# A change to a kernel

A Trainium2 kernel in raw Bass. Each change is traced through the code before it is run; then its result is given, and at the end why.

## The inputs

From the reference program:

~~~python
kernel_name = 'mk_seq_postln_d1_jaxref_r8_bf8921'
_drawn_inputs = setup_inputs
def setup_inputs(seed: int=0):
    np.random.seed(seed)
    _w = jnp.asarray
    def _L0_attn_setup():
        import jax, jax.numpy as jnp
        import numpy as np
        DIM = 128
        HEADS = 16
        DIM_HEAD = 64
        key = jax.random.key(seed)
        ks = jax.random.split(key, 6)
        inner = HEADS * DIM_HEAD
        s = lambda fan_in: 1.0 / np.sqrt(fan_in)
        return {'x': jax.random.normal(ks[0], (4, 512, DIM), dtype=jnp.float32), 'W_qkv': jax.random.normal(ks[1], (DIM, inner * 3), dtype=jnp.float32) * s(DIM), 'W_f': jax.random.normal(ks[2], (DIM_HEAD, DIM_HEAD), dtype=jnp.float32) * s(DIM_HEAD), 'b_f': jax.random.normal(ks[3], (DIM_HEAD,), dtype=jnp.float32) * 0.01, 'W_out': jax.random.normal(ks[4], (inner, DIM), dtype=jnp.float32) * s(inner), 'b_out': jax.random.normal(ks[5], (DIM,), dtype=jnp.float32) * 0.01}
    _L0_attn_in = _L0_attn_setup()
    def _L0_ffn_setup():
        import jax, jax.numpy as jnp
        import numpy as np
        NUM_EXPERTS = 8
        TOP_K = 2
        key = jax.random.key(seed)
        ks = jax.random.split(key, 6)
        B, S, D, F = (2, 256, 128, 512)
        E = NUM_EXPERTS
        sd = 1.0 / np.sqrt(D)
        sf = 1.0 / np.sqrt(F)
        return {'x': jax.random.normal(ks[0], (B, S, D), dtype=jnp.float32), 'gate_w': jax.random.normal(ks[1], (E, D), dtype=jnp.float32) * sd, 'w1': jax.random.uniform(ks[2], (F, E, D), dtype=jnp.float32, minval=-sd, maxval=sd), 'b1': jax.random.uniform(ks[3], (E, F), dtype=jnp.float32, minval=-sd, maxval=sd), 'w2': jax.random.uniform(ks[4], (D, E, F), dtype=jnp.float32, minval=-sf, maxval=sf), 'b2': jax.random.uniform(ks[5], (E, D), dtype=jnp.float32, minval=-sf, maxval=sf)}
    _L0_ffn_in = _L0_ffn_setup()
    _d = {'L0_attn_x': _L0_attn_in['x'], 'L0_attn_W_qkv': _L0_attn_in['W_qkv'], 'L0_attn_W_f': _L0_attn_in['W_f'], 'L0_attn_b_f': _L0_attn_in['b_f'], 'L0_attn_W_out': _L0_attn_in['W_out'], 'L0_attn_b_out': _L0_attn_in['b_out'], 'L0_ffn_gate_w': _L0_ffn_in['gate_w'], 'L0_ffn_w1': _L0_ffn_in['w1'], 'L0_ffn_b1': _L0_ffn_in['b1'], 'L0_ffn_w2': _L0_ffn_in['w2'], 'L0_ffn_b2': _L0_ffn_in['b2']}
    _x0 = _d['L0_attn_x']
    _d['L0_attn_x'] = jax.random.normal(jax.random.fold_in(jax.random.key(seed), 1), (8, 512, 128), dtype=_x0.dtype)
    del _x0
    return _d
def setup_inputs(seed=0):
    import zlib
    import numpy as np
    out = dict(_drawn_inputs(seed))
    spreads = {}
    factors = {'L0_attn_b_f': 8.0, 'L0_attn_b_out': 4.464, 'L0_ffn_b1': 7.025, 'L0_ffn_b2': 4.959}
    for name, (base, spread) in spreads.items():
        noise = np.random.default_rng([zlib.crc32(name.encode()), seed]).standard_normal(out[name].shape)
        drawn = base * np.exp(spread * noise) if base else spread * noise
        out[name] = jnp.asarray(drawn.astype(out[name].dtype))
    for name, factor in factors.items():
        out[name] = (out[name] * factor).astype(out[name].dtype)
    return out
~~~

## The kernel

This version passes the check below. Parts that the changes do not touch are left out, as marked.

~~~python
from contextlib import ExitStack
import numpy as np
import concourse.bass as bass
from concourse import mybir
ALU = mybir.AluOpType
ACT = mybir.ActivationFunctionType
AX_X = mybir.AxisListType.X
F32 = mybir.dt.float32
F32R = mybir.dt.float32r
BF16 = mybir.dt.bfloat16
I32 = mybir.dt.int32
U32 = mybir.dt.uint32
ds = bass.ds
P = 128
D = 128
B, S = 8, 512
N = B * S
TILES = S // P
H, DH = 16, 64
HD = H * DH
CH = HD // P
E, F = 8, 512
FC = F // P
TOPK = 2
BLK = 256
NBLK = (N * TOPK + E * (BLK - 1)) // BLK
REGION = N + BLK
ROW = D + 4
FILL = 4
XS_ROWS = E * REGION + 1024
NOWHERE = E * REGION
LN_EPS = 1e-5
NORM_EPS = 1e-6
RSQRT_SEED = float(0x5F3759DF)
SLOTS = 6
PARTS_AT = (0, 4, 6)
W1_ROW = F + FC
_C = {}
_at = 0
for _name, _n in (("ident", P), ("tri", P), ("ones", P), ("mask", CH * H), ("iota", E), ("dest", TILES * TOPK),
                  ("first", E), ("block", NBLK), ("step", E * 16), ("upto", E * E),
                  ("sel", CH * P)):
    _C[_name] = (_at, _at + _n)
    _at += _n
C_COLS = _at
C_KEPT = _C["sel"][0]
def shape_constants():
    c = np.zeros((P, C_COLS), np.float32)
    def put(name, value):
        lo, hi = _C[name]
        value = np.asarray(value, np.float32).reshape(-1, hi - lo)
        c[:len(value) if len(value) > 1 else P, lo:hi] = value
    p = np.arange(P)
    put("ident", np.eye(P))
    put("tri", p[:, None] < p[None, :])
    put("ones", np.ones((P, P)))
    put("mask", (p[:, None, None] // DH + 2 * np.arange(CH)[None, :, None] == np.arange(H)[None, None, :]))
    put("iota", np.arange(E)[None])
    put("dest", p[:, None, None] + P * np.arange(TILES)[None, :, None] + N * np.arange(TOPK)[None, None, :])
    put("first", (REGION * np.arange(E))[None])
    put("sel", (p[:, None, None] % H == 2 * np.arange(CH)[None, :, None] + p[None, None, :] // DH)
        & np.isin(p // H, PARTS_AT)[:, None, None])
    put("block", np.arange(NBLK)[None])
    put("step", np.broadcast_to(BLK * np.arange(16)[None, :], (E, 16)).reshape(1, -1))
    put("upto", (np.arange(E)[None, :] <= np.arange(E)[:, None]).reshape(1, -1))
    return c
def program(nc, x, xT, wqkvT, wf, bf, wout, bout, gwT, w1, w2, b2, consts, out):
    ctx = ExitStack()
    with ctx:
        def sb(name, shape, dt=F32):
            return ctx.enter_context(nc.sbuf_tensor(name, shape, dt))
        def pb(name, shape, dt=F32):
            return ctx.enter_context(nc.psum_tensor(name, shape, dt))
        def sem(name):
            return ctx.enter_context(nc.semaphore(name))
        xs = nc.dram_tensor("expert_rows", [XS_ROWS, ROW], F32, kind="Internal").ap()
        ys = nc.dram_tensor("expert_results", [TOPK * N, D], F32, kind="Internal").ap()
        b2p = nc.dram_tensor("b2_parts", [3, S + E * D], BF16, kind="Internal").ap()
        cst = sb("cst", [P, C_KEPT])
        def con(name, rows=P):
            lo, hi = _C[name]
            return cst[0:rows, lo:hi]
        x_raw = sb("x_raw", [P, B * TILES, D])
        xT_raw = sb("xT_raw", [P, N + S])
        x1 = sb("x1", [P, B * TILES, D])
        wq_hi, wq_lo = sb("wq_hi", [P, HD], F32R), sb("wq_lo", [P, HD], F32R)
        wk_hi, wk_lo = sb("wk_hi", [P, HD], F32R), sb("wk_lo", [P, HD], F32R)
        vo_hi, vo_lo = sb("vo_hi", [P, H * D], F32R), sb("vo_lo", [P, H * D], F32R)
        xT_hi, xT_lo = sb("xT_hi", [P, S], F32R), sb("xT_lo", [P, S], F32R)
# ... lines 90 to 134 left out
        wqkvT_sb = q_act[:, :, :].rearrange("p c s -> p (c s)")[:, 0:3 * HD].rearrange("p (c d) -> p c d", d=D)
        q_space = q_act[:, :, :].rearrange("p c s -> p (c s)")
        sel_f = q_space[:, 3 * HD:3 * HD + CH * P]
        woutd = x1[:, 0:2 * CH, :].rearrange("p (c a) d -> p c a d", a=2)
        bias_raw = x1[0:1, 2 * CH:2 * CH + (S + E * D) // D, :].rearrange("p c d -> p (c d)")
        zT = qn[:, 3, :]
        krow = qn[0:1, 1:3, :].rearrange("p a s -> p (a s)")
        bias_row = [t.bitcast(BF16)[:, 0:S + E * D] for t in (
            krow[:, :], ksd[0:1, :, :, :].rearrange("p c r h -> p (c r h)"), rn[0:1, :, :].rearrange("p a s -> p (a s)"))]
        past = krow[:, 0:2 * NBLK * E].rearrange("p (a n e) -> p a n e", a=2, e=E)
        b2_row = [zT[0:3, :].bitcast(BF16)[:, u * D:(u + 1) * D] for u in range(SLOTS)]
        hT = [q_space[:, v * FC * BLK:(v + 1) * FC * BLK].rearrange("p (c s) -> p c s", c=FC) for v in range(2)]
        yrow = [q_space[:, 2 * FC * BLK + 2 * u * D:2 * FC * BLK + 2 * (u + 1) * D].rearrange("p (c d) -> p c d", d=D) for u in range(SLOTS)]
        w1_raw = [xT_raw[:, u * W1_ROW:(u + 1) * W1_ROW] for u in range(SLOTS)]
        xrow = [rows[:, u, :, :] for u in range(TILES)] + [
            x_raw[:, FC * SLOTS:, :].rearrange("p c d -> p (c d)")[:, u * 2 * ROW:(u + 1) * 2 * ROW].rearrange("p (c d) -> p c d", d=ROW)
            for u in range(SLOTS - TILES)]
        w2_raw = [x_raw[:, FC * u:FC * u + FC, :] for u in range(SLOTS)]
        ya = x_raw
        yb = xT_raw[:, 0:N].rearrange("p (t d) -> p t d", d=D)
        def diagonal(g, half):
            cs = g[:, half * CH // 2:(half + 1) * CH // 2, :, :, :].rearrange("p c a b d -> p c (a b) d")
            return cs[:, :, 0:4:3, :]
        psA = pb("psA", [P, 2, 1024])
# ... lines 159 to 170 left out
        in_c, in_fold, in_x0, in_x, in_small, in_bias = (sem(n) for n in ("in_c", "in_fold", "in_x0", "in_x", "in_small", "in_bias"))
        cleared, zero_ready, filled, b2_stored, bf_in = (sem(n) for n in ("cleared", "zero_ready", "filled", "b2_stored", "bf_in"))
        cast, bias_step, fold_pe, fold_hi, fold_lo, mean_pe, gwc_ready = (
            sem(n) for n in ("cast", "bias_step", "fold_pe", "fold_hi", "fold_lo", "mean_pe", "gwc_ready"))
        xT_h, xT_l, x_h, x_l = (sem(n) for n in ("xT_h", "xT_l", "x_h", "x_l"))
        k_pe, k_h, k_l, q_pe, q_done, g_pe, g_h, g_l, m_pe, m_h, m_l = (
            sem(n) for n in ("k_pe", "k_h", "k_l", "q_pe", "q_done", "g_pe", "g_h", "g_l", "m_pe", "m_h", "m_l"))
        ks_pe, krow_done, ksT_pe, ks_done, n_pe, n_step, bc_pe, qn_done, qn_h, qn_l, o_pe, zT_done = (
            sem(n) for n in ("ks_pe", "krow_done", "ksT_pe", "ks_done", "n_pe", "n_step", "bc_pe", "qn_done", "qn_h", "qn_l", "o_pe", "zT_done"))
        z_pe, l_pe, c_pe, st_step, ln_step, x1_done, route, exp_done, scattered, table = (
            sem(n) for n in ("z_pe", "l_pe", "c_pe", "st_step", "ln_step", "x1_done", "route", "exp_done", "scattered", "table"))
        e_x, e_w, e_v, e_out = ([sem(f"{n}{u}") for u in range(SLOTS)] for n in ("e_x", "e_w", "e_v", "e_out"))
        e_T, e_Th, e_Tl, e_wh, e_wl, e_up, e_gelu, e_down, e_y0, e_y = (
            sem(n) for n in ("e_T", "e_Th", "e_Tl", "e_wh", "e_wl", "e_up", "e_gelu", "e_down", "e_y0", "e_y"))
        in_sel, g_cleared, tab_step, qn_lp = sem("in_sel"), sem("g_cleared"), sem("tab_step"), sem("qn_lp")
        f_in, f_sum, f_out = ([sem(f"{n}{u}") for u in range(4)] for n in ("f_in", "f_sum", "f_out"))
        f_z, f_stats, f_ln, f_norm = (sem(n) for n in ("f_z", "f_stats", "f_ln", "f_norm"))
        N_STEPS, LN_STEPS, ST_STEPS, ROUTE_STEPS = 7, 15, 2 * TILES, 24
        TOP_AT, HOT_AT = 10, 13
        class Steps:
            def __init__(self, eng, which, done):
                self.eng, self.which, self.n = eng, which, done
            def __call__(self, ins):
                ins.then_inc(self.which, 1)
                self.n = self.n + 1
            def wait(self):
                self.eng.wait_ge(self.which, self.n)
        def wait_alone(eng, which, value):
            eng.wait_ge(which, value)
            eng.nop(nofuse=True)
        def batches(eng, body):
            body(0, False, True)
            body(1, True, True)
            with eng.Fori(2, B) as b:
                body(b, True, True)
            body(B, True, False)
        def blocks(eng, body):
            for u in range(SLOTS):
                body(u, u, 0)
            with eng.Fori(1, NBLK // SLOTS) as i:
                for u in range(SLOTS):
                    body(SLOTS * i + u, u, i)
            for u in range(NBLK % SLOTS):
                body(NBLK // SLOTS * SLOTS + u, u, NBLK // SLOTS)
        def earlier(n, u, i, back):
            return n - back, (u - back) % SLOTS, i - (u < back)
        last_blocks = [(n, n % SLOTS, n // SLOTS) for n in (NBLK - 2, NBLK - 1)]
        def later(n, least):
            return not isinstance(n, int) or n >= least
        def groups(body):
            for h in range(2):
                for j in range(4):
                    body(h, j, 4 * h + j)
        block = ctx.enter_context(nc.Block())
        @block.sync
        def _(sp):
            sp.wait_ge(cleared, 2)
            sp.dma_start(wqkvT_sb, wqkvT.rearrange("(c p) d -> p c d", p=P)).then_inc(in_fold, 16)
            for r in (0, DH):
                sp.dma_start(wfd[r:r + DH, r:r + DH], wf).then_inc(in_fold, 16)
            wout_v = wout.rearrange("(c a p) n -> a p c n", a=2, p=DH)
            for a in range(2):
                sp.dma_start(woutd[DH * a:DH * a + DH, :, a, :], wout_v[a]).then_inc(in_fold, 16)
            x_v = x.rearrange("(t p) d -> p t d", p=P)
            sp.dma_start(xT_raw[:, 0:S], xT[:, 0:S]).then_inc(in_x0, 16)
            sp.dma_start(x_raw[:, 0:TILES, :], x_v[:, 0:TILES, :]).then_inc(in_x0, 16)
            sp.dma_start(xT_raw[:, S:N], xT[:, S:]).then_inc(in_x, 16)
            sp.dma_start(x_raw[:, TILES:, :], x_v[:, TILES:, :]).then_inc(in_x, 16)
            sp.wait_ge(zero_ready, 2)
            sp.wait_ge(bf_in, 48)
            sp.dma_start(xs.rearrange("(p r f) c -> p r (f c)", p=P, f=FILL),
                         zeros[:, :, :].rearrange("p f c -> p (f c)")[:, None, :]
                         .broadcast_to([P, XS_ROWS // P // FILL, FILL * ROW])).then_inc(filled, 16)
            sp.wait_ge(b2_stored, 48)
            sp.wait_ge(table, 2)
            def load_weights(n, u):
                expert = sp.value_load(tabi[0:1, 0, ds(n, 1)], min_val=0, max_val=E - 1)
                sp.dma_start(w1_raw[u], w1[ds(expert, 1), :, :].rearrange("a p n -> (a p) n")).then_inc(e_w[u], 16)
                sp.dma_start(w2_raw[u][:, :, :], w2[ds(expert, 1), :, :].rearrange("a p (c n) -> (a p) c n", c=FC)).then_inc(e_v[u], 16)
                sp.dma_start(b2_row[u][:, :], b2p[:, ds(expert * D + S, D)]).then_inc(e_v[u], 16)
            def load_rows(n, u):
                first = sp.value_load(tabi[0:1, 1, ds(n, 1)], min_val=0, max_val=NOWHERE)
                sp.dma_start(xrow[u], xs[ds(first, BLK), :].rearrange("(c p) d -> p c d", p=P)).then_inc(e_x[u], 16)
            for u in range(SLOTS):
                load_weights(u, u)
            sp.wait_ge(scattered, 16 * TILES * TOPK * B)
            for u in range(SLOTS):
                load_rows(u, u)
            def load(n, u, i):
                if isinstance(n, int) and n < SLOTS:
                    return
                wait_alone(sp, e_down, n - SLOTS + 1)
                load_weights(n, u)
                wait_alone(sp, e_y, n - SLOTS + 1)
                wait_alone(sp, e_out[u], 32 * i)
                load_rows(n, u)
            blocks(sp, load)
            for u in range(SLOTS):
                sp.wait_ge(e_out[u], 32 * ((NBLK - u + SLOTS - 1) // SLOTS))
            ya_v = ys[0:N, :].rearrange("(t p) d -> p t d", p=P)
            yb_v = ys[N:2 * N, :].rearrange("(t p) d -> p t d", p=P)
            def fetch(h, j, g):
                at = slice(g * TILES, (g + 1) * TILES)
                if h:
                    sp.wait_ge(f_sum[j], h)
                sp.dma_start(ya[:, at, :], ya_v[:, at, :]).then_inc(f_in[j], 16)
                sp.dma_start(yb[:, at, :], yb_v[:, at, :]).then_inc(f_in[j], 16)
            groups(fetch)
        @block.gpsimd
        def _(pool):
            pool.memset(wfd[:, :], 0.0).then_inc(cleared, 1)
            pool.memset(x1[:, 0:2 * CH, :], 0.0).then_inc(cleared, 1)
            pool.memset(xT_raw[:, N:], 0.0)
            for g in (g_hi, g_lo):
                pool.memset(g[:, :, :, :, :].rearrange("p c a b d -> p (c a b d)").bitcast(F32), 0.0).then_inc(g_cleared, 1)
            def low(out_, full_, hi_):
                return pool.tensor_tensor(out_, full_, hi_.bitcast(F32), ALU.subtract)
            def scatter(b, prev, cur):
                if prev:
                    for c in range(1, CH, 2):
                        pool.wait_ge(qn_h, CH * (b - 1) + c + 1)
                        low(qn_lo[:, c % 2, :], qn[:, c % 4, :], qn_hi[:, c % 2, :]).then_inc(qn_lp, 1)
                if cur:
                    pool.wait_ge(x_h, b + 1)
                    low(x_lo[:, :, :], x_raw[:, ds(b * TILES, TILES), :], x_hi[:, :, :]).then_inc(x_l, 1)
                    pool.wait_ge(xT_h, b + 2)
                    low(xT_lo[:, :], xT_raw[:, ds((b + 1) * S, S)], xT_hi[:, :]).then_inc(xT_l, 1)
                if not prev:
                    return
                if isinstance(b, int) and b == 1:
                    pool.wait_ge(filled, 16)
                wait_alone(pool, route, ROUTE_STEPS * b)
                for j in range(TILES):
                    for k in range(TOPK):
                        pool.indirect_dma_start(xs, bass.IndirectOffsetOnAxis(ap=pos[:, j, k:k + 1], axis=0),
                                                rows[:, j, k, :], None).then_inc(scattered, 16)
            pool.wait_ge(xT_h, 1)
            low(xT_lo[:, :], xT_raw[:, 0:S], xT_hi[:, :]).then_inc(xT_l, 1)
            batches(pool, scatter)
            def store(n, u, i):
                wait_alone(pool, e_y, n + 1)
                for c in range(2):
                    pool.indirect_dma_start(ys, bass.IndirectOffsetOnAxis(ap=xrow[u][:, c, D:D + 1].bitcast(I32), axis=0),
                                            yrow[u][:, c, :], None, bounds_check=TOPK * N - 1, oob_is_err=False).then_inc(e_out[u], 16)
            blocks(pool, store)
            def add(h, j, g):
                at = slice(g * TILES, (g + 1) * TILES)
                pool.wait_ge(f_in[j], 32 * (h + 1))
                pool.tensor_tensor(ya[:, at, :], ya[:, at, :], yb[:, at, :], ALU.add).then_inc(f_sum[j], 1)
            groups(add)
        @block.tensor
        def _(pe):
            mm = pe.matmul
            def three(outp, a_hi, a_lo, b_hi, b_lo, start=True, stop=True):
                mm(outp, a_hi, b_hi, start=start, stop=False)
                mm(outp, a_hi, b_lo, start=False, stop=False)
                return mm(outp, a_lo, b_hi, start=False, stop=stop)
            pe.wait_ge(in_fold, 80)
            for part in range(2):
                for c in range(CH):
                    last = mm(psA[:, part, c * P:(c + 1) * P], wqkvT_sb[:, part * CH + c, :], wfd[:, :], start=True, stop=True)
                last.then_inc(fold_pe, 1)
            for half in range(2):
                pe.wait_ge(fold_lo, half + 1)
                for c in range(CH // 2):
                    cc = half * CH // 2 + c
                    last = mm(psA[:, half, c * 256:(c + 1) * 256], wqkvT_sb[:, 2 * CH + cc, :], woutd[:, cc, :, :], start=True, stop=True)
                last.then_inc(fold_pe, 1)
            pe.wait_ge(in_c, 16)
# ... lines 340 to 344 left out
            pe.wait_ge(fold_lo, 4)
            def attention(b, prev, cur):
                def spread(c):
                    if c == 0:
                        pe.wait_ge(n_step, N_STEPS * b)
                        pe.wait_ge(g_l, 2 * b)
                    if c >= 2:
                        pe.wait_ge(qn_done, CH * (b - 1) + c - 1)
                    mm(psG[:, c % 2, :], sel_b[:, c, :], rT[:, :], start=True, stop=True).then_inc(bc_pe, 1)
                def output(c):
                    if c == 0:
                        pe.wait_ge(m_l, 2 * b)
                        pe.wait_ge(route, ROUTE_STEPS * (b - 1))
                    pe.wait_ge(qn_lp if c % 2 else qn_l, CH // 2 * (b - 1) + c // 2 + 1)
                    three(psO[:, :], m_hi[:, c, :], m_lo[:, c, :], qn_hi[:, c % 2, :], qn_lo[:, c % 2, :],
                          start=c == 0, stop=c == CH - 1).then_inc(o_pe, 1)
# ... lines 361 to 388 left out
                def logits():
                    pe.wait_ge(zT_done, b)
                    for j in range(TILES):
                        last = mm(psS_l[:, j, :], zT[:, j * P:(j + 1) * P], gwc[:, :], start=True, stop=True)
                    last.then_inc(l_pe, 1)
                    for j in range(TILES):
                        last = pe.transpose(psO_z[:, j, :], zT[:, j * P:(j + 1) * P], con("ident"))
                    last.then_inc(z_pe, 1)
                def ranks():
                    pe.wait_ge(x1_done, TILES * b)
                    pe.wait_ge(route, ROUTE_STEPS * (b - 1) + HOT_AT)
                    mm(psO_c[:, :, :], tri_b[:, :], hot_sum[:, :, :], start=True, stop=False)
                    for j in range(TILES):
                        last = mm(psO_c[:, j + 1:, :], ones_b[:, :], hot_sum[:, j:j + 1, :].broadcast_to([P, TILES - j, E]),
                                  start=False, stop=j == TILES - 1)
                    last.then_inc(c_pe, 1)
                def sums():
                    pe.wait_ge(q_done, CH // 2 * b + 1)
                    pe.wait_ge(k_l, TILES * (b + 1))
                    for h in range(2):
                        cols = slice(h * 512, (h + 1) * 512)
                        for t in range(TILES):
                            mm(psA_k[:, cols], ones_r[:, :], k_hi[:, t, cols], start=t == 0, stop=False)
                            last = mm(psA_k[:, cols], ones_r[:, :], k_lo[:, t, cols], start=False, stop=t == TILES - 1)
                    last.then_inc(ks_pe, 1)
                def turn_sums():
                    pe.wait_ge(krow_done, b + 1)
                    if prev:
                        pe.wait_ge(qn_done, CH * b)
                    for c in range(CH):
                        last = mm(psG_k[:, c, :], krow[0:1, c * P:(c + 1) * P], con("ones", 1)[:, 0:2], start=True, stop=True)
                    last.then_inc(ksT_pe, 1)
                def gram(h):
                    if h == 0:
                        pe.wait_ge(x_l, b + 1)
                    else:
                        pe.wait_ge(ks_done, b + 1)
                    cols = slice(h * 512, (h + 1) * 512)
                    for t in range(TILES):
                        last = three(psG[:, h, :], x_hi[:, t, :], x_lo[:, t, :], k_hi[:, t, cols], k_lo[:, t, cols],
                                     start=t == 0, stop=t == TILES - 1)
                    last.then_inc(g_pe, 1)
                def norms():
                    pe.wait_ge(ks_done, b + 1)
                    pe.wait_ge(q_done, CH // 2 * b + 3)
                    if prev:
                        pe.wait_ge(route, ROUTE_STEPS * (b - 1) + 1)
                    for c in range(CH):
                        if c == 6:
                            pe.wait_ge(q_done, CH // 2 * (b + 1))
                        last = mm(psS[:, :], ksd[:, c, :, :].rearrange("p r h -> p (r h)"), q_act[:, c, :], start=c == 0, stop=c == CH - 1)
                    last.then_inc(n_pe, 1)
                def mix(half):
                    pe.wait_ge(g_l, 2 * b + half + 1)
                    for i in range(CH // 2):
                        c = half * CH // 2 + i
                        for a in range(2):
                            cols = slice((2 * c + a) * D, (2 * c + a + 1) * D)
                            g = [part[:, c, a, :, :].rearrange("p b d -> p (b d)") for part in (g_hi, g_lo)]
                            last = three(psA_m[:, half, i, :], *g, vo_hi[:, cols], vo_lo[:, cols], start=a == 0, stop=a == 1)
                    last.then_inc(m_pe, 1)
# ... lines 450 to 484 left out
            def turn_rows(n, u, i):
                pe.wait_ge(e_x[u], 16 * i + 16)
                if later(n, 2):
                    pe.wait_ge(e_Tl, n - 1)
                for c in range(2):
                    last = pe.transpose(psX[u % 2][:, c * P:(c + 1) * P], xrow[u][:, c, 0:D], con("ident"))
                last.then_inc(e_T, 1)
            def first_layer(n, u, i):
                v = u % 2
                pe.wait_ge(e_Tl, n + 1)
                pe.wait_ge(e_wl, n + 1)
                if later(n, 2):
                    pe.wait_ge(e_gelu, FC * (n - 1))
                at = slice(v * BLK, (v + 1) * BLK)
                for c in range(FC):
                    w = slice(v * F + c * P, v * F + (c + 1) * P)
                    last = three(psH[v][:, c, :], wq_hi[:, w], wq_lo[:, w], xT_hi[:, at], xT_lo[:, at])
                    last.then_inc(e_up, 1)
            def second_layer(n, u, i):
                v = u % 2
                pe.wait_ge(e_v[u], 32 * i + 32)
                pe.wait_ge(e_gelu, FC * (n + 1))
                if later(n, 2):
                    pe.wait_ge(e_y, n - 1)
                for t in range(2):
                    mm(psY[v][:, t, :], ones_b[0:3, :], b2_row[u][:, :], start=True, stop=False)
                    for c in range(FC):
                        last = mm(psY[v][:, t, :], hT[v][:, c, t * P:(t + 1) * P], w2_raw[u][:, c, :], start=False, stop=c == FC - 1)
                last.then_inc(e_down, 1)
            def experts(n, u, i):
                turn_rows(n, u, i)
                if later(n, 1):
                    first_layer(*earlier(n, u, i, 1))
                if later(n, 2):
                    second_layer(*earlier(n, u, i, 2))
            blocks(pe, experts)
            first_layer(*last_blocks[1])
            second_layer(*last_blocks[0])
            second_layer(*last_blocks[1])
        @block.scalar
        def _(act):
            def hi(out_, in_, func=ACT.Copy, **kw):
                return act.activation(out_, in_, func, **kw)
            act.dma_start(cst[:, :], consts[:, 0:C_KEPT]).then_inc(in_c, 16)
            act.dma_start(sel_f, consts[:, C_KEPT:]).then_inc(in_sel, 16)
            act.dma_start(bias_raw[:, 0:S].rearrange("p (h d) -> p h d", d=DH), bf[None, None, :].broadcast_to([1, S // DH, DH])).then_inc(in_bias, 16)
            act.dma_start(bias_raw[:, S:], b2).then_inc(in_bias, 16)
            act.dma_start(gw[:, :], gwT).then_inc(in_small, 16)
            act.dma_start(bout_col[:, :], bout.rearrange("(d a) -> d a", a=1)).then_inc(in_small, 16)
            act.dma_start(bf_col[0:DH, :], bf.rearrange("(d a) -> d a", a=1)).then_inc(in_small, 16)
            act.dma_start(bf_col[DH:P, :], bf.rearrange("(d a) -> d a", a=1)).then_inc(in_small, 16)
            act.wait_ge(bias_step, 5)
            for i in range(3):
                act.dma_start(bf_rows[i:i + 1, :], bias_row[i][:, 0:S]).then_inc(bf_in, 16)
                act.dma_start(b2p[i:i + 1, :], bias_row[i]).then_inc(b2_stored, 16)
            folded = [(wq_hi[:, :], 0), (wk_hi[:, :], 1), (vo_hi[:, 0:1024], 0), (vo_hi[:, 1024:], 1)]
            for i, (to, half) in enumerate(folded):
                act.wait_ge(fold_pe, i + 1)
                hi(to, psA[:, half, :]).then_inc(fold_hi, 1)
            act.wait_ge(in_x0, 32)
            hi(xT_hi[:, :], xT_raw[:, 0:S]).then_inc(xT_h, 1)
            def attention(b, prev, cur):
                def out_hi(c):
                    act.wait_ge(qn_done, CH * (b - 1) + c + 1)
                    act.wait_ge(o_pe, CH * (b - 1) + max(c - 1, 0))
                    hi(qn_hi[:, c % 2, :], qn[:, c % 4, :]).then_inc(qn_h, 1)
                def key_hi(t):
                    act.wait_ge(k_pe, TILES * b + t + 1)
                    if t == 0:
                        act.wait_ge(g_pe, 2 * b)
                        act.wait_ge(ks_pe, b)
                    hi(k_hi[:, t, :], psA[:, t % 2, :], ACT.Relu).then_inc(k_h, 1)
                def query(i):
                    act.wait_ge(q_pe, CH // 2 * b + i + 1)
                    if prev:
                        act.wait_ge(n_pe, b)
                        act.wait_ge(qn_done, CH * (b - 1) + 2 * i + 2)
                    hi(q_act[:, 2 * i:2 * i + 2, :], psA[:, (i + i // 2) % 2, :].rearrange("p (c s) -> p c s", c=2), ACT.Relu,
                       bias=bf_col[:, 0:1]).then_inc(q_done, 1)
                if prev:
                    out_hi(0)
                if cur:
                    key_hi(0)
                for t in range(TILES):
                    if prev:
                        if t:
                            out_hi(2 * t)
                        out_hi(2 * t + 1)
                    if cur:
                        if t + 1 < TILES:
                            key_hi(t + 1)
                        else:
                            query(0)
                if cur:
                    query(1)
                    act.wait_ge(g_pe, 2 * b)
                    hi(x_hi[:, :, :], x_raw[:, ds(b * TILES, TILES), :]).then_inc(x_h, 1)
                    act.wait_ge(ks_pe, b + 1)
                    if prev:
                        act.wait_ge(o_pe, CH * b)
                    hi(krow[:, :], psA_k[0:1, :]).then_inc(krow_done, 1)
                    query(2)
                    query(3)
                if prev:
                    act.wait_ge(ln_step, LN_STEPS * b)
                    for j in range(TILES):
                        act.activation(x1[:, ds((b - 1) * TILES + j, 1), :], psO_z[:, j:j + 1, :], ACT.Identity,
                                       bias=ln[:, 3, j:j + 1], scale=ln[:, 1, j:j + 1]).then_inc(x1_done, 1)
                    act.wait_ge(route, ROUTE_STEPS * (b - 1) + TOP_AT)
                    act.activation(tope[:, :, :], topd[:, :, :], ACT.Exp).then_inc(exp_done, 1)
                if cur:
                    if isinstance(b, int) and b == 0:
                        act.wait_ge(in_x, 32)
                    act.wait_ge(q_pe, CH // 2 * (b + 1))
                    hi(xT_hi[:, :], xT_raw[:, ds((b + 1) * S, S)]).then_inc(xT_h, 1)
                    for h in range(2):
                        act.wait_ge(g_pe, 2 * b + h + 1)
                        if h == 0:
                            act.wait_ge(g_cleared, 2)
                            act.wait_ge(m_pe, 2 * b)
                        hi(diagonal(g_hi, h), psG[:, h, :].rearrange("p (c a d) -> p c a d", a=2, d=DH)).then_inc(g_h, 1)
                    for h in range(2):
                        act.wait_ge(m_pe, 2 * b + h + 1)
                        if h == 0:
                            act.wait_ge(o_pe, CH * b)
                        hi(m_hi[:, h * CH // 2:(h + 1) * CH // 2, :], psA_m[:, h, :, :]).then_inc(m_h, 1)
            batches(act, attention)
            act.wait_ge(xT_l, B + 1)
            def gelu(n, u, i):
                v = u % 2
                act.wait_ge(e_w[u], 16 * i + 16)
                for c in range(FC):
                    act.wait_ge(e_up, FC * n + c // 2 * 2 + 2)
                    if c == 0 and later(n, 2):
                        act.wait_ge(e_down, n - 1)
                    act.activation(hT[v][:, c, :], psH[v][:, c, :], ACT.Gelu_apprx_tanh,
                                   bias=w1_raw[u][:, F + c:F + c + 1]).then_inc(e_gelu, 1)
            def experts(n, u, i):
                act.wait_ge(e_T, n + 1)
                if later(n, 2):
                    act.wait_ge(e_up, FC * (n - 1))
                v = u % 2
                hi(xT_hi[:, v * BLK:(v + 1) * BLK], psX[v]).then_inc(e_Th, 1)
                if later(n, 1):
                    gelu(*earlier(n, u, i, 1))
            blocks(act, experts)
            gelu(*last_blocks[1])
            out_v = out.rearrange("b (t p) d -> p (b t) d", p=P)
            def finish(h, j, g):
                act.wait_ge(f_ln, LN_STEPS * (h + 1))
                for t in range(TILES):
                    at = slice(g * TILES + t, g * TILES + t + 1)
                    col = slice(j * TILES + t, j * TILES + t + 1)
                    act.activation(yb[:, at, :], x1[:, at, :], ACT.Identity,
                                   bias=ln[:, 3, col], scale=ln[:, 1, col]).then_inc(f_norm, 1)
                act.wait_ge(f_norm, TILES * (g + 1))
                at = slice(g * TILES, (g + 1) * TILES)
                act.dma_start(out_v[:, at, :], yb[:, at, :]).then_inc(f_out[j], 16)
            groups(finish)
            for j in range(4):
                act.wait_ge(f_out[j], 32)
        @block.vector
        def _(dve):
            def lo(out_, full_, hi_):
                return dve.tensor_tensor(out_, full_, hi_.bitcast(F32), ALU.subtract)
            def norm_steps(step, cols):
                v, y, t, nb = (ln[:, i, cols] for i in range(4))
# ... lines 652 to 673 left out
            dve.tensor_copy(tri_b[:, :], con("tri")).then_inc(cast, 1)
            dve.wait_ge(in_sel, 16)
            dve.tensor_copy(sel_b[:, :, :], sel_f.rearrange("p (c m) -> p c m", c=CH)).then_inc(cast, 1)
            dve.tensor_copy(base[:, :], con("first")).then_inc(cast, 1)
            dve.tensor_copy(dest[:, :, :], con("dest").rearrange("p (t k) -> p t k", k=TOPK)).then_inc(cast, 1)
            dve.wait_ge(in_bias, 32)
            step = Steps(dve, bias_step, 0)
            for i in range(3):
# ... lines 682 to 688 left out
            for i, (h_, l_, half) in enumerate(folded):
                dve.wait_ge(fold_hi, i + 1)
                lo(l_, psA[:, half, :], h_).then_inc(fold_lo, 1)
            dve.wait_ge(b2_stored, 48)
            dve.wait_ge(bf_in, 48)
            dve.wait_ge(mean_pe, 1)
            dve.wait_ge(in_small, 64)
            dve.scalar_tensor_tensor(gwc[:, :], psS[:, 0:E], -1.0 / D, gw[:, :], ALU.mult, ALU.add).then_inc(gwc_ready, 1)
            def attention(b, prev, cur):
                def normalise(c):
                    dve.wait_ge(bc_pe, CH * (b - 1) + c + 1)
                    if c >= 4 and c % 2:
                        dve.wait_ge(qn_lp, CH // 2 * (b - 1) + c // 2 - 1)
                    elif c >= 4:
                        dve.wait_ge(qn_l, CH // 2 * (b - 1) + c // 2 - 1)
                    dve.tensor_tensor(qn[:, c % 4, :], q_act[:, c, :], psG[:, c % 2, :], ALU.mult).then_inc(qn_done, 1)
                def out_lo(c):
                    dve.wait_ge(qn_h, CH * (b - 1) + c + 1)
                    lo(qn_lo[:, c % 2, :], qn[:, c % 4, :], qn_hi[:, c % 2, :]).then_inc(qn_l, 1)
                def key_lo(t):
                    dve.wait_ge(k_h, TILES * b + t + 1)
                    dve.scalar_tensor_tensor(k_lo[:, t, :], psA[:, t % 2, :], 0.0, k_hi[:, t, :].bitcast(F32),
                                             ALU.max, ALU.subtract).then_inc(k_l, 1)
# ... lines 712 to 743 left out
                def place():
                    dve.wait_ge(c_pe, b)
                    step(dve.tensor_tensor(rank[:, :, :], psO_c[:, 0:TILES, :], base[:, None, :].broadcast_to([P, TILES, E]), ALU.add))
                    step.wait()
                    step(dve.tensor_tensor(base[:, :], base[:, :], psO_c[:, TILES, :], ALU.add))
                    step(dve.tensor_tensor(picked[:, :, :, :], hot[:, :, :, :],
                                           rank[:, :, None, :].broadcast_to([P, TILES, TOPK, E]), ALU.mult))
                    step.wait()
                    step(dve.tensor_reduce(posf[:, :, :], picked[:, :, :, :], AX_X, ALU.add))
                    step.wait()
                    step(dve.tensor_copy(pos[:, :, :], posf[:, :, :]))
# ... lines 755 to 787 left out
                if cur:
                    dve.wait_ge(ksT_pe, b + 1)
                    dve.wait_ge(n_pe, b)
                    dve.tensor_tensor(ksd[:, :, :, :], con("mask").rearrange("p (c h) -> p c h", h=H)[:, :, None, :].broadcast_to([P, CH, P // H, H]),
                                      psG_k[:, :, 0:1][:, :, :, None].broadcast_to([P, CH, P // H, H]), ALU.mult).then_inc(ks_done, 1)
                if prev:
                    choose()
                def gram_lo(h):
                    dve.wait_ge(g_h, 2 * b + h + 1)
                    lo(diagonal(g_lo, h), psG[:, h, :].rearrange("p (c a d) -> p c a d", a=2, d=DH), diagonal(g_hi, h)).then_inc(g_l, 1)
                def mixed_lo(h):
                    cs = slice(h * CH // 2, (h + 1) * CH // 2)
                    dve.wait_ge(m_h, 2 * b + h + 1)
                    lo(m_lo[:, cs, :], psA_m[:, h, :, :], m_hi[:, cs, :]).then_inc(m_l, 1)
                if cur:
                    dve.wait_ge(n_pe, b + 1)
# ... lines 804 to 858 left out
            def result(n, u, i):
                v = u % 2
                dve.wait_ge(e_down, n + 1)
                if later(n, SLOTS):
                    dve.wait_ge(e_out[u], 32 * i)
                dve.tensor_scalar(yrow[u][:, 0, :], psY[v][:, 0, :], xrow[u][:, 0, D + 1:D + 2], None, ALU.mult).then_inc(e_y0, 1)
                dve.tensor_scalar(yrow[u][:, 1, :], psY[v][:, 1, :], xrow[u][:, 1, D + 1:D + 2], None, ALU.mult).then_inc(e_y, 1)
            def experts(n, u, i):
                v = u % 2
                at, ws = slice(v * BLK, (v + 1) * BLK), slice(v * F, (v + 1) * F)
                dve.wait_ge(e_w[u], 16 * i + 16)
                if later(n, 2):
                    dve.wait_ge(e_up, FC * (n - 1))
                dve.tensor_copy(wq_hi[:, ws], w1_raw[u][:, 0:F]).then_inc(e_wh, 1)
                dve.wait_ge(e_wh, n + 1)
                lo(wq_lo[:, ws], w1_raw[u][:, 0:F], wq_hi[:, ws]).then_inc(e_wl, 1)
                dve.wait_ge(e_Th, n + 1)
                lo(xT_lo[:, at], psX[v], xT_hi[:, at]).then_inc(e_Tl, 1)
                if later(n, 2):
                    result(*earlier(n, u, i, 2))
            blocks(dve, experts)
            result(*last_blocks[0])
            result(*last_blocks[1])
            def add_and_measure(h, j, g):
                at = slice(g * TILES, (g + 1) * TILES)
                dve.wait_ge(f_sum[j], h + 1)
                dve.tensor_tensor(x1[:, at, :], x1[:, at, :], ya[:, at, :], ALU.add).then_inc(f_z, 1)
                wait_alone(dve, f_z, g + 1)
                st = Steps(dve, f_stats, ST_STEPS * g)
# ... lines 888 to 894 left out
                if j == 3:
                    st.wait()
                    if h:
                        dve.wait_ge(f_norm, 4 * TILES)
                    norm_steps(Steps(dve, f_ln, LN_STEPS * h), slice(0, 4 * TILES))
            groups(add_and_measure)
def kernel(L0_attn_x, L0_attn_W_qkv, L0_attn_W_f, L0_attn_b_f, L0_attn_W_out, L0_attn_b_out,
           L0_ffn_gate_w, L0_ffn_w1, L0_ffn_b1, L0_ffn_w2, L0_ffn_b2):
    import concourse.bacc as bacc
    from concourse.bass_utils import run_bass_kernel_spmd
    def f(a):
        return np.ascontiguousarray(a)
    x = np.asarray(L0_attn_x).reshape(N, D)
    w1 = np.transpose(np.asarray(L0_ffn_w1), (1, 2, 0))
    b1 = np.transpose(np.asarray(L0_ffn_b1).reshape(E, FC, P), (0, 2, 1))
    w2 = np.transpose(np.asarray(L0_ffn_w2).reshape(D, E, FC, P), (1, 3, 2, 0)).reshape(E, P, FC * D)
    arrays = {
        "x": f(x), "xT": f(x.T), "wqkvT": f(np.asarray(L0_attn_W_qkv).T), "wf": f(L0_attn_W_f), "bf": f(L0_attn_b_f),
        "wout": f(L0_attn_W_out), "bout": f(L0_attn_b_out), "gwT": f(np.asarray(L0_ffn_gate_w).T),
        "w1": f(np.concatenate([w1, b1], axis=2)), "w2": f(w2), "b2": f(np.asarray(L0_ffn_b2).reshape(1, E * D)),
        "consts": shape_constants(),
    }
    nc = bacc.Bacc("TRN2", target_bir_lowering=False, num_devices=1)
    args = {n: nc.dram_tensor(n, a.shape, mybir.dt.from_np(a.dtype), kind="ExternalInput").ap() for n, a in arrays.items()}
    out = nc.dram_tensor("out", (B, S, D), F32, kind="ExternalOutput").ap()
    program(nc, out=out, **args)
    r = run_bass_kernel_spmd(nc, [arrays], core_ids=[0])
    return r.results[0]["out"]
~~~

## The check

Each version is built for the chip and then run in the instruction-level simulator with its race detector on. The run must end, and the outputs must be finite and agree with the reference within bounds. A version can fail by a data race, a semaphore race, a deadlock, NaN or inf, wrong values, a read of memory that it has not written, or a refusal by the build. The simulator fills memory that was never written with NaN and refuses most reads of bytes that still belong to an earlier tile.

## Change 1, to the kernel above

~~~diff
--- before.py
+++ after.py
@@ -34,7 +34,7 @@
 RSQRT_SEED = float(0x5F3759DF)
 SLOTS = 6
 PARTS_AT = (0, 4, 6)
-W1_ROW = F + FC
+W_ROW = F + FC + FC * D
 _C = {}
 _at = 0
 for _name, _n in (("ident", P), ("tri", P), ("ones", P), ("mask", CH * H), ("iota", E), ("dest", TILES * TOPK),
@@ -64,7 +64,7 @@
     put("step", np.broadcast_to(BLK * np.arange(16)[None, :], (E, 16)).reshape(1, -1))
     put("upto", (np.arange(E)[None, :] <= np.arange(E)[:, None]).reshape(1, -1))
     return c
-def program(nc, x, xT, wqkvT, wf, bf, wout, bout, gwT, w1, w2, b2, consts, out):
+def program(nc, x, xT, wqkvT, wf, bf, wout, bout, gwT, w12, b2, consts, out):
     ctx = ExitStack()
     with ctx:
         def sb(name, shape, dt=F32):
@@ -145,11 +145,12 @@
         b2_row = [zT[0:3, :].bitcast(BF16)[:, u * D:(u + 1) * D] for u in range(SLOTS)]
         hT = [q_space[:, v * FC * BLK:(v + 1) * FC * BLK].rearrange("p (c s) -> p c s", c=FC) for v in range(2)]
         yrow = [q_space[:, 2 * FC * BLK + 2 * u * D:2 * FC * BLK + 2 * (u + 1) * D].rearrange("p (c d) -> p c d", d=D) for u in range(SLOTS)]
-        w1_raw = [xT_raw[:, u * W1_ROW:(u + 1) * W1_ROW] for u in range(SLOTS)]
+        w_raw = [xT_raw[:, u * W_ROW:(u + 1) * W_ROW] for u in range(4)] + [
+            x_raw[:, :, :].rearrange("p c d -> p (c d)")[:, u * W_ROW:(u + 1) * W_ROW] for u in range(SLOTS - 4)]
         xrow = [rows[:, u, :, :] for u in range(TILES)] + [
-            x_raw[:, FC * SLOTS:, :].rearrange("p c d -> p (c d)")[:, u * 2 * ROW:(u + 1) * 2 * ROW].rearrange("p (c d) -> p c d", d=ROW)
+            x_raw[:, 3 * B:, :].rearrange("p c d -> p (c d)")[:, u * 2 * ROW:(u + 1) * 2 * ROW].rearrange("p (c d) -> p c d", d=ROW)
             for u in range(SLOTS - TILES)]
-        w2_raw = [x_raw[:, FC * u:FC * u + FC, :] for u in range(SLOTS)]
+        w2_raw = [w[:, F + FC:].rearrange("p (c n) -> p c n", c=FC) for w in w_raw]
         ya = x_raw
         yb = xT_raw[:, 0:N].rearrange("p (t d) -> p t d", d=D)
         def diagonal(g, half):
@@ -182,7 +183,7 @@
         e_x, e_w, e_v, e_out = ([sem(f"{n}{u}") for u in range(SLOTS)] for n in ("e_x", "e_w", "e_v", "e_out"))
         e_T, e_Th, e_Tl, e_wh, e_wl, e_up, e_gelu, e_down, e_y0, e_y = (
             sem(n) for n in ("e_T", "e_Th", "e_Tl", "e_wh", "e_wl", "e_up", "e_gelu", "e_down", "e_y0", "e_y"))
-        in_sel, g_cleared, tab_step, qn_lp = sem("in_sel"), sem("g_cleared"), sem("tab_step"), sem("qn_lp")
+        in_xr0, in_fold_v, in_sel, g_cleared, tab_step, qn_lp = sem("in_xr0"), sem("in_fold_v"), sem("in_sel"), sem("g_cleared"), sem("tab_step"), sem("qn_lp")
         f_in, f_sum, f_out = ([sem(f"{n}{u}") for u in range(4)] for n in ("f_in", "f_sum", "f_out"))
         f_z, f_stats, f_ln, f_norm = (sem(n) for n in ("f_z", "f_stats", "f_ln", "f_norm"))
         N_STEPS, LN_STEPS, ST_STEPS, ROUTE_STEPS = 7, 15, 2 * TILES, 24
@@ -224,16 +225,19 @@
         block = ctx.enter_context(nc.Block())
         @block.sync
         def _(sp):
-            sp.wait_ge(cleared, 2)
-            sp.dma_start(wqkvT_sb, wqkvT.rearrange("(c p) d -> p c d", p=P)).then_inc(in_fold, 16)
+            wqkv_v = wqkvT.rearrange("(c p) d -> p c d", p=P)
+            sp.dma_start(wqkvT_sb[:, 0:2 * CH, :], wqkv_v[:, 0:2 * CH, :]).then_inc(in_fold, 16)
+            sp.wait_ge(cleared, 1)
             for r in (0, DH):
                 sp.dma_start(wfd[r:r + DH, r:r + DH], wf).then_inc(in_fold, 16)
+            x_v = x.rearrange("(t p) d -> p t d", p=P)
+            sp.dma_start(xT_raw[:, 0:S], xT[:, 0:S]).then_inc(in_x0, 16)
+            sp.dma_start(wqkvT_sb[:, 2 * CH:, :], wqkv_v[:, 2 * CH:, :]).then_inc(in_fold_v, 16)
+            sp.wait_ge(cleared, 2)
             wout_v = wout.rearrange("(c a p) n -> a p c n", a=2, p=DH)
             for a in range(2):
-                sp.dma_start(woutd[DH * a:DH * a + DH, :, a, :], wout_v[a]).then_inc(in_fold, 16)
-            x_v = x.rearrange("(t p) d -> p t d", p=P)
-            sp.dma_start(xT_raw[:, 0:S], xT[:, 0:S]).then_inc(in_x0, 16)
-            sp.dma_start(x_raw[:, 0:TILES, :], x_v[:, 0:TILES, :]).then_inc(in_x0, 16)
+                sp.dma_start(woutd[DH * a:DH * a + DH, :, a, :], wout_v[a]).then_inc(in_fold_v, 16)
+            sp.dma_start(x_raw[:, 0:TILES, :], x_v[:, 0:TILES, :]).then_inc(in_xr0, 16)
             sp.dma_start(xT_raw[:, S:N], xT[:, S:]).then_inc(in_x, 16)
             sp.dma_start(x_raw[:, TILES:, :], x_v[:, TILES:, :]).then_inc(in_x, 16)
             sp.wait_ge(zero_ready, 2)
@@ -245,16 +249,18 @@
             sp.wait_ge(table, 2)
             def load_weights(n, u):
                 expert = sp.value_load(tabi[0:1, 0, ds(n, 1)], min_val=0, max_val=E - 1)
-                sp.dma_start(w1_raw[u], w1[ds(expert, 1), :, :].rearrange("a p n -> (a p) n")).then_inc(e_w[u], 16)
-                sp.dma_start(w2_raw[u][:, :, :], w2[ds(expert, 1), :, :].rearrange("a p (c n) -> (a p) c n", c=FC)).then_inc(e_v[u], 16)
+                sp.dma_start(w_raw[u], w12[ds(expert, 1), :, :].rearrange("a p n -> (a p) n")).then_inc(e_w[u], 16)
                 sp.dma_start(b2_row[u][:, :], b2p[:, ds(expert * D + S, D)]).then_inc(e_v[u], 16)
             def load_rows(n, u):
                 first = sp.value_load(tabi[0:1, 1, ds(n, 1)], min_val=0, max_val=NOWHERE)
                 sp.dma_start(xrow[u], xs[ds(first, BLK), :].rearrange("(c p) d -> p c d", p=P)).then_inc(e_x[u], 16)
-            for u in range(SLOTS):
+            for u in range(2):
                 load_weights(u, u)
             sp.wait_ge(scattered, 16 * TILES * TOPK * B)
-            for u in range(SLOTS):
+            for u in range(2):
+                load_rows(u, u)
+            for u in range(2, SLOTS):
+                load_weights(u, u)
                 load_rows(u, u)
             def load(n, u, i):
                 if isinstance(n, int) and n < SLOTS:
@@ -276,6 +282,14 @@
                 sp.dma_start(ya[:, at, :], ya_v[:, at, :]).then_inc(f_in[j], 16)
                 sp.dma_start(yb[:, at, :], yb_v[:, at, :]).then_inc(f_in[j], 16)
             groups(fetch)
+            out_v = out.rearrange("b (t p) d -> p (b t) d", p=P)
+            def write(h, j, g):
+                sp.wait_ge(f_norm, TILES * (g + 1))
+                at = slice(g * TILES, (g + 1) * TILES)
+                sp.dma_start(out_v[:, at, :], yb[:, at, :]).then_inc(f_out[j], 16)
+            groups(write)
+            for j in range(4):
+                sp.wait_ge(f_out[j], 32)
         @block.gpsimd
         def _(pool):
             pool.memset(wfd[:, :], 0.0).then_inc(cleared, 1)
@@ -325,11 +339,12 @@
                 mm(outp, a_hi, b_hi, start=start, stop=False)
                 mm(outp, a_hi, b_lo, start=False, stop=False)
                 return mm(outp, a_lo, b_hi, start=False, stop=stop)
-            pe.wait_ge(in_fold, 80)
+            pe.wait_ge(in_fold, 48)
             for part in range(2):
                 for c in range(CH):
                     last = mm(psA[:, part, c * P:(c + 1) * P], wqkvT_sb[:, part * CH + c, :], wfd[:, :], start=True, stop=True)
                 last.then_inc(fold_pe, 1)
+            pe.wait_ge(in_fold_v, 48)
             for half in range(2):
                 pe.wait_ge(fold_lo, half + 1)
                 for c in range(CH // 2):
@@ -502,7 +517,7 @@
                     last.then_inc(e_up, 1)
             def second_layer(n, u, i):
                 v = u % 2
-                pe.wait_ge(e_v[u], 32 * i + 32)
+                pe.wait_ge(e_v[u], 16 * i + 16)
                 pe.wait_ge(e_gelu, FC * (n + 1))
                 if later(n, 2):
                     pe.wait_ge(e_y, n - 1)
@@ -525,14 +540,16 @@
         def _(act):
             def hi(out_, in_, func=ACT.Copy, **kw):
                 return act.activation(out_, in_, func, **kw)
+            act.dma_start(bias_raw[:, 0:S].rearrange("p (h d) -> p h d", d=DH), bf[None, None, :].broadcast_to([1, S // DH, DH])).then_inc(in_bias, 16)
+            act.dma_start(bias_raw[:, S:], b2).then_inc(in_bias, 16)
             act.dma_start(cst[:, :], consts[:, 0:C_KEPT]).then_inc(in_c, 16)
             act.dma_start(sel_f, consts[:, C_KEPT:]).then_inc(in_sel, 16)
-            act.dma_start(bias_raw[:, 0:S].rearrange("p (h d) -> p h d", d=DH), bf[None, None, :].broadcast_to([1, S // DH, DH])).then_inc(in_bias, 16)
-            act.dma_start(bias_raw[:, S:], b2).then_inc(in_bias, 16)
             act.dma_start(gw[:, :], gwT).then_inc(in_small, 16)
             act.dma_start(bout_col[:, :], bout.rearrange("(d a) -> d a", a=1)).then_inc(in_small, 16)
             act.dma_start(bf_col[0:DH, :], bf.rearrange("(d a) -> d a", a=1)).then_inc(in_small, 16)
             act.dma_start(bf_col[DH:P, :], bf.rearrange("(d a) -> d a", a=1)).then_inc(in_small, 16)
+            act.wait_ge(in_x0, 16)
+            hi(xT_hi[:, :], xT_raw[:, 0:S]).then_inc(xT_h, 1)
             act.wait_ge(bias_step, 5)
             for i in range(3):
                 act.dma_start(bf_rows[i:i + 1, :], bias_row[i][:, 0:S]).then_inc(bf_in, 16)
@@ -541,8 +558,6 @@
             for i, (to, half) in enumerate(folded):
                 act.wait_ge(fold_pe, i + 1)
                 hi(to, psA[:, half, :]).then_inc(fold_hi, 1)
-            act.wait_ge(in_x0, 32)
-            hi(xT_hi[:, :], xT_raw[:, 0:S]).then_inc(xT_h, 1)
             def attention(b, prev, cur):
                 def out_hi(c):
                     act.wait_ge(qn_done, CH * (b - 1) + c + 1)
@@ -577,6 +592,8 @@
                             query(0)
                 if cur:
                     query(1)
+                    if not prev:
+                        act.wait_ge(in_xr0, 16)
                     act.wait_ge(g_pe, 2 * b)
                     hi(x_hi[:, :, :], x_raw[:, ds(b * TILES, TILES), :]).then_inc(x_h, 1)
                     act.wait_ge(ks_pe, b + 1)
@@ -618,7 +635,7 @@
                     if c == 0 and later(n, 2):
                         act.wait_ge(e_down, n - 1)
                     act.activation(hT[v][:, c, :], psH[v][:, c, :], ACT.Gelu_apprx_tanh,
-                                   bias=w1_raw[u][:, F + c:F + c + 1]).then_inc(e_gelu, 1)
+                                   bias=w_raw[u][:, F + c:F + c + 1]).then_inc(e_gelu, 1)
             def experts(n, u, i):
                 act.wait_ge(e_T, n + 1)
                 if later(n, 2):
@@ -629,7 +646,6 @@
                     gelu(*earlier(n, u, i, 1))
             blocks(act, experts)
             gelu(*last_blocks[1])
-            out_v = out.rearrange("b (t p) d -> p (b t) d", p=P)
             def finish(h, j, g):
                 act.wait_ge(f_ln, LN_STEPS * (h + 1))
                 for t in range(TILES):
@@ -637,12 +653,7 @@
                     col = slice(j * TILES + t, j * TILES + t + 1)
                     act.activation(yb[:, at, :], x1[:, at, :], ACT.Identity,
                                    bias=ln[:, 3, col], scale=ln[:, 1, col]).then_inc(f_norm, 1)
-                act.wait_ge(f_norm, TILES * (g + 1))
-                at = slice(g * TILES, (g + 1) * TILES)
-                act.dma_start(out_v[:, at, :], yb[:, at, :]).then_inc(f_out[j], 16)
             groups(finish)
-            for j in range(4):
-                act.wait_ge(f_out[j], 32)
         @block.vector
         def _(dve):
             def lo(out_, full_, hi_):
@@ -869,9 +880,9 @@
                 dve.wait_ge(e_w[u], 16 * i + 16)
                 if later(n, 2):
                     dve.wait_ge(e_up, FC * (n - 1))
-                dve.tensor_copy(wq_hi[:, ws], w1_raw[u][:, 0:F]).then_inc(e_wh, 1)
+                dve.tensor_copy(wq_hi[:, ws], w_raw[u][:, 0:F]).then_inc(e_wh, 1)
                 dve.wait_ge(e_wh, n + 1)
-                lo(wq_lo[:, ws], w1_raw[u][:, 0:F], wq_hi[:, ws]).then_inc(e_wl, 1)
+                lo(wq_lo[:, ws], w_raw[u][:, 0:F], wq_hi[:, ws]).then_inc(e_wl, 1)
                 dve.wait_ge(e_Th, n + 1)
                 lo(xT_lo[:, at], psX[v], xT_hi[:, at]).then_inc(e_Tl, 1)
                 if later(n, 2):
@@ -911,7 +922,7 @@
     arrays = {
         "x": f(x), "xT": f(x.T), "wqkvT": f(np.asarray(L0_attn_W_qkv).T), "wf": f(L0_attn_W_f), "bf": f(L0_attn_b_f),
         "wout": f(L0_attn_W_out), "bout": f(L0_attn_b_out), "gwT": f(np.asarray(L0_ffn_gate_w).T),
-        "w1": f(np.concatenate([w1, b1], axis=2)), "w2": f(w2), "b2": f(np.asarray(L0_ffn_b2).reshape(1, E * D)),
+        "w12": f(np.concatenate([w1, b1, w2], axis=2)), "b2": f(np.asarray(L0_ffn_b2).reshape(1, E * D)),
         "consts": shape_constants(),
     }
     nc = bacc.Bacc("TRN2", target_bir_lowering=False, num_devices=1)
~~~

### Trace

1. The hunks in order.
 - `W_ROW` = 512+4+512 = 1028 replaces `W1_ROW` = 516.
 - `program` takes `w12` in place of `w1`, `w2`.
 - `w_raw` puts slots 0-3 in `xT_raw` and slots 4-5 in `x_raw`; `w2_raw` becomes a view of it; the xrow base becomes `3 * B`.
 - New semaphores `in_xr0`, `in_fold_v`.
 - SP start: DMAs reordered and split, waits on `cleared` split.
 - SP weights: one DMA on `e_w`, and b2 alone on `e_v`; slots 2-5 load after `scattered`.
 - SP end: output DMAs and `f_out` waits move here from ACT.
 - PE: `in_fold` 48, `in_fold_v` 48, `e_v` 16*i+16.
 - ACT: bias DMAs first, `xT_hi` early, `in_xr0` wait at b=0, gelu bias from `w_raw`, output DMAs gone.
 - DVE: `w_raw` reads.
 - Host: `w12` concatenated.

2. Geometry. `xT_raw` has N+S = 4608 columns. Slots 0-3 cover 0:1028, 1028:2056, 2056:3084, 3084:4112. Slot 3 crosses N = 4096 into the zero pad, but stays inside the tensor. `x_raw` has 32*128 = 4096 columns; slots 4-5 cover 0:2056. `3 * B` = 24 = the old `FC * SLOTS`, so xrow 4 and 5 sit at 3072:3600. These do not meet. `w[:, F + FC:]` is 512 columns, split as 4x128, still F32 like the old view, so the matmul operand dtype is unchanged. Total SBUF does not grow.

3. Host layout. `w1` is (8,128,512), `b1` (8,128,4), `w2` (8,128,512). Concatenation on axis 2 gives (8,128,1028), matching the DMA's 128x1028 and the offsets 0, 512 and 516. The rows are in the order that each old load used.

4. SP start. Does the first `wqkvT_sb` DMA need `cleared`? It writes q_act columns 0:2048; the two cleared memsets touch `wfd` and `x1`. No. `wfd` DMAs wait `cleared` 1, and `pool.memset(wfd...)` is the first of the two increments. Could the x1 memset supply the 1? Both are Pool instructions in one FIFO, and an instruction completes only when all eight cores have, so 1 means wfd is zero. The `woutd` DMAs, which overwrite the x1 memset, wait `cleared` 2.

5. Fold counts. `in_fold`: 16 (q and k chunks) + 2*16 (wf) = 48; PE waits 48 and reads chunks 0..15 with `wfd`. `in_fold_v`: 16 (chunks 16..23) + 32 (wout) = 48; PE waits 48 and reads chunks `2 * CH + cc` = 16..23 and `woutd`. Every byte is covered by a full total. A hidden wait on `in_fold` 80 or `in_x0` 32 would now never end, but PE's 340 to 344 and DVE's early lines are left out and show nothing; the printed users are all updated.

6. ACT start. Bias DMAs write x1 row 0, tiles 16..27; the x1 memset covers tiles 0..15 and wout the same, so order is free. `act.wait_ge(in_x0, 16)` now stands before the `bias_step` wait. Is there a cycle? The xT DMA needs only `cleared` 1, from Pool's first instruction. Pool's wait on `xT_h` 1 comes after its memsets. DVE's bias steps follow casts and `in_bias`, both DMAs issued before ACT's wait. There is no loop. `xT_hi` is read for keys later; nothing printed uses it as setup scratch, though lines 90 to 134 are left out.

7. `x_raw` at b=0. `hi(x_hi...)` now has `if not prev: act.wait_ge(in_xr0, 16)`; prev is False only in `body(0, False, True)`. Pool's `low(x_lo...)` waits `x_h` 1, raised by that activation, so it inherits the order. For b=1 and up, `in_x` 32 is waited at the end of b=0. `xT_lo` inherits `in_x0` through `xT_h` 1. Reads of `x_raw` or `xT_raw` in DVE's left-out attention lines cannot be seen.

8. Early weight loads. Slots 0 and 1 load after `table` 2, into xT_raw 0:2056. The old code at the same point wrote 0:3096 of xT_raw and tiles 0..23 of x_raw, so the new region is a subset. The writer of `table` is in left-out lines.

9. Slot 3 against the last batch. The residual batch and pad columns 3584:4112 were never touched by the old weights. The load is issued after `scattered` 16*4*2*8 = 1024, so all scatters have landed. Who read the pad? ACT at b=7: `xT_raw[:, ds((b + 1) * S, S)]` = 4096:4608. In b=8 the same FIFO engine runs `out_hi`, x1 and exp, on which the `route` steps that Pool waits for depend. Pool's `low(xT_lo...)` at b=7 also reads the pad, and no PE batch consumes it. Could the scatter DMAs finish while slow Q7 cores are still in it? The Trainium skill's GPSIMD engine reference warns that consecutive Pool instructions are no barrier between cores. But at b=8 Pool first runs four `low(qn_lo...)` with `qn_lp`; each core finishes its earlier share before these, and the increment needs all eight. PE's `output(c)` waits `qn_lp`, giving `o_pe`, then z, then logits and route, which gates the scatters. The read is therefore finished. Pool's pad memset is older still.

10. Slots 4-5 at x_raw 0:2056: `x_hi` and `x_lo` reads of those tiles ended with batch 4, and the load comes later than before. xrow 0-3 in `rows` are loaded after `scattered`, as are xrow 4 and 5.

11. Does PE read w2 before it lands? `second_layer` waits `e_v[u]` 16*i+16, now only b2. The w2 half rides on `e_w`. It also waits `e_gelu` ≥ 4(n+1), and ACT's gelu for block n first waits `e_w[u]` 16*i+16. n=0: e_w[0]≥16, e_gelu≥4. n=20 (u=2, i=3): e_w[2]≥64, e_gelu≥84. n=38 (u=2, i=6): e_w[2]≥112, e_gelu≥156. gelu increments are in block order on one engine, so the wait carries the DMA's completion to PE.

12. Reload. Block n waits `e_down` ≥ n-5, i.e. second_layer(n-6) finished. That follows gelu(n-6), which read the bias, and first_layer(n-6), which waited `e_wl`, so DVE's two reads are done. w2 itself was read by the counted matmuls. Both `e_w` waiters have passed before the next increment, and so has `e_v`'s one. NBLK = 10232//256 = 39, with three tail bodies: slots 0-2, i=6.

13. SP preload order. Rows 0-1, then weights and rows for 2..5; no wait stands between. PE needs e_x[0], DVE e_w[0]; all are issued without dependence on experts. No deadlock.

14. Tail. `fetch` for h=1 waits `f_sum[j]` ≥1, which Pool gives from h=0 fetches alone, so putting all fetches before `write` closes no cycle. `write` waits `f_norm` 4(g+1): 4, then 20 at g=4, 32 at g=7; ACT increments it in that order, 4 per group. Each yb tile range is one group's and is not rewritten. Dropping ACT's own `f_norm` wait leaves only activations there. DVE's `f_norm` ≥16 before the second norm protects `ln`. `f_out[j]` receives 2*16 = 32, waited on SP.

15. End of slots against final fetch. SP waits every `e_out[u]`, which follows `e_y`, `e_down` and all weight reads; `ya` and `yb` may then overwrite.

16. Weighing. No fault appears in the printed lines. The riskiest access is slot 3's DMA into xT_raw 3084:4112, closed by the wait on `scattered` together with the `qn_lp` chain. Next is w2 through `e_w`, closed by `pe.wait_ge(e_gelu, FC * (n + 1))`. What remains is hidden uses of the changed semaphores or of `W1_ROW`. The forecast is a pass.

Verdict before the run: it passes the check (chance of passing: 88 in 100).

### Result

The version passed the check.

## Why change 1 passed

A near version failed with a semaphore race:

~~~text
SemaphoreRace: Activation (I-2475) waits for semaphore $102 in_x0 >= 16, which can be met by SP (I-56) (incremented it to 16) and also by SP (I-61) (incremented it to 32): on hardware the wait may pass after either.
~~~

From that version to this one:

~~~diff
--- before.py
+++ after.py
@@ -184,5 +184,5 @@
         e_T, e_Th, e_Tl, e_wh, e_wl, e_up, e_gelu, e_down, e_y0, e_y = (
             sem(n) for n in ("e_T", "e_Th", "e_Tl", "e_wh", "e_wl", "e_up", "e_gelu", "e_down", "e_y0", "e_y"))
-        in_fold_v, in_sel, g_cleared, tab_step, qn_lp = sem("in_fold_v"), sem("in_sel"), sem("g_cleared"), sem("tab_step"), sem("qn_lp")
+        in_xr0, in_fold_v, in_sel, g_cleared, tab_step, qn_lp = sem("in_xr0"), sem("in_fold_v"), sem("in_sel"), sem("g_cleared"), sem("tab_step"), sem("qn_lp")
         f_in, f_sum, f_out = ([sem(f"{n}{u}") for u in range(4)] for n in ("f_in", "f_sum", "f_out"))
         f_z, f_stats, f_ln, f_norm = (sem(n) for n in ("f_z", "f_stats", "f_ln", "f_norm"))
@@ -238,5 +238,5 @@
             for a in range(2):
                 sp.dma_start(woutd[DH * a:DH * a + DH, :, a, :], wout_v[a]).then_inc(in_fold_v, 16)
-            sp.dma_start(x_raw[:, 0:TILES, :], x_v[:, 0:TILES, :]).then_inc(in_x0, 16)
+            sp.dma_start(x_raw[:, 0:TILES, :], x_v[:, 0:TILES, :]).then_inc(in_xr0, 16)
             sp.dma_start(xT_raw[:, S:N], xT[:, S:]).then_inc(in_x, 16)
             sp.dma_start(x_raw[:, TILES:, :], x_v[:, TILES:, :]).then_inc(in_x, 16)
@@ -593,4 +593,6 @@
                 if cur:
                     query(1)
+                    if not prev:
+                        act.wait_ge(in_xr0, 16)
                     act.wait_ge(g_pe, 2 * b)
                     hi(x_hi[:, :, :], x_raw[:, ds(b * TILES, TILES), :]).then_inc(x_h, 1)
~~~

The easiest place to break was the first input pair. `act.wait_ge(in_x0, 32)` used to cover both the xT and the x load. The change moves ACT's read of `xT_raw[:, 0:S]` early, with `act.wait_ge(in_x0, 16)`, while the x load is issued later.

In the near version that x load still carried `.then_inc(in_x0, 16)`. Two SP DMAs then fed one semaphore, and the message names them: I-56 "incremented it to 16", I-61 "incremented it to 32", either able to meet ACT's wait for 16. The DMA page gives the chip's side: up to 16 engines finish independently, so increments of two DMAs in flight on one semaphore can fill a partial count before the first has landed. `xT_hi` could then be made from stale columns (not run on a chip).

Here the x load increments `in_xr0`. `in_x0` gets one 16 in all, so `>= 16` means that the xT DMA has landed. The read of `x_raw` has its own wait, `act.wait_ge(in_xr0, 16)` under `if not prev`, before `hi(x_hi[:, :, :], ...)`. The old kernel was protected because its wait asked for the full 32. The rule comes from the message, and the DMA page supports it.

The trace in hindsight. The forecast was right. Steps 6 and 7 reach the deciding lines, but neither states that `in_x0` now has a single incrementer; step 6 argues cycles and step 7 orders `x_raw`. Step 5 does the full-total count only for the fold semaphores.

Step 9's "then z, then logits and route" holds if z is read as `zT`: `logits()` waits `zT_done`. It would not hold for `z_pe`, which `logits()` raises after `l_pe`. Its conclusion stands either way.

Steps 5, 6, 7, 8 and 16 leaned on left-out lines; the pass settles their doubts about stale waits on `in_fold` or `in_x0` and a leftover `W1_ROW` for the simulator. The 16-per-block count of `e_v` and w2 ordered through `e_gelu` also held.

To carry over. When a wait for the sum of several DMAs is lowered so that a reader can start after the first, check that any other DMA that still increments the same semaphore is ordered after that wait or after the increments that it counts, and that the data split off has its own wait before its first reader.
